# A change to a kernel

A Trainium2 kernel in raw Bass. Each change is traced through the code before it is run; then its result is given, and at the end why.

## The inputs

From the reference program:

~~~python
kernel_name = 'mk_vit_tower_d1_tok_img1024_r4_d50052'
~~~

The reference program's inputs, by name, type and shape:

~~~text
x: float32 [16, 256, 256, 1]
L0_tok_Wa: float32 [1024, 1]
L0_tok_ba: float32 [1]
L0_tok_Wd1: float32 [3072, 3]
L0_tok_bd1: float32 [3]
L0_tok_Wd2: float32 [12288, 3]
L0_tok_bd2: float32 [3]
L0_tok_Wd3: float32 [49152, 3]
L0_tok_bd3: float32 [3]
L0_attn_Wq: float32 [256, 256]
L0_attn_bq: float32 [256]
L0_attn_Wk: float32 [256, 256]
L0_attn_bk: float32 [256]
L0_attn_Wv: float32 [256, 256]
L0_attn_bv: float32 [256]
L0_ffn_w1: float32 [1024, 256]
L0_ffn_b1: float32 [1024]
L0_ffn_w2: float32 [256, 1024]
L0_ffn_b2: float32 [256]
~~~

## The kernel

This version passes the check below. Parts that the changes do not touch are left out, as marked.

~~~python
from contextlib import ExitStack
import concourse.bass as bass
from concourse import mybir
ALU = mybir.AluOpType
ACT = mybir.ActivationFunctionType
AX_X = mybir.AxisListType.X
F32 = mybir.dt.float32
BF16 = mybir.dt.bfloat16
FP16 = mybir.dt.float16
FP8 = mybir.dt.float8e4
I32 = mybir.dt.int32
P = 128
IMAGES = 16
PAIRS = IMAGES // 2
TOK = 256
E = 256
HEADS = 16
HD = E // HEADS
W = 64
HID = 4 * E
EPS = 1e-5
BIG = 3.0e38
PARTS = ((0, 0), (0, 1), (0, 2), (1, 0), (1, 1), (2, 0))
KROWS = HD * len(PARTS)
VW = HD + 1
XC = 8 * 128
D1, D2, D3, DA = 0, 768, 960, 1008
OFF = dict(load_h=-6, ln1_stats=-4, ln1_rstd=-3, ln1_norm=-2, n1_hi=-2, n1_lo=-1, tr1=0, qt=1, q_rest=3, q_mid=4,
           q_low=5, put_q=6, kt=3, k_rest=5, k_mid=6, k_low=7, put_k=8, get0=8, get1=12, sa=12, v=12, v_again=13, max0=16, mt0=18,
           max1=20, mt1=22, load_res=22, sb=20, pv=21, ae0=25, ae1=29, res=30, ln2_stats=31, ln2_rstd=32, ln2_norm=33,
           n2_hi=34, n2_lo=35, tr2=36, up0=37, up1=38, up2=39, up3=40, down=42, out_add=45, store=46)
TOFF = dict(x_load=-28, wave_cols=-23, wave_rows=-22, wave_2=-21, wave_3=-20, dot0=-21, dot1=-21, dot2=-18, dots_2=-18,
            dots_3=-17, sums=-17, logits=-16, expo=-15, gates=-15, scale_deep=-14, scale_1=-13, merge_3=-13, merge_2=-12,
            merge_lo=-11, merge_hi=-10, merge_even=-9, merge_odd=-8, h_store=-7)
FIRST_SLOT = min(TOFF.values())
FIRST_ROUND, LAST_ROUND = 3, 6
LAST_SLOT = 8 * (IMAGES - 1) + max(OFF.values())
W_GROUPS = (dict(max=-8, sum=-7, scale=-7, split=-6, matrices=(0, 3)),
            dict(max=20, sum=22, scale=22, split=24, matrices=(3, 4)))
WARM_UP = {20: 12}
W2_SLOT = 27
GENERAL = ((0, 0, "up3", 0), (0, 1, "tr1", 1), (1, 1, "qt", 0), (2, 0, "down", 1), (3, 0, "kt", 0), (4, 0, "tr2", 1),
           (4, 1, "v", 0), (5, 0, "up0", 1), (6, 0, "up1", 0), (7, 0, "up2", 1))
BANK = {name: bank for _, _, name, bank in GENERAL}
HI_LO = ((0, 0), (0, 1), (1, 0))
N_SCALE = 2.0 ** 11
W_TOP = 2.0 ** 14
W_LEAST = 2.0 ** -100
class Image:
    def __init__(self, r, c):
        self.r, self.c = r, c
        self.par = c % 2
        self.static = isinstance(r, int)
    def count(self, per, add=0):
        k = per * self.c + add
        return k if self.static else self.r * (2 * per) + k
    def half(self, per, add=0):
        k = per * (self.c // 2) + add
        return k if self.static else self.r * per + k
    def past(self, n):
        return not self.static or self.c >= n
    def back(self, n):
        return Image(self.r, self.c - n)
class Slot:
    def __init__(self, r, s):
        self.r, self.s = r, s
        self.static = isinstance(r, int)
    def image(self, off):
        c, rest = divmod(self.s - off, 8)
        if rest or (self.static and not 0 <= c < IMAGES):
            return None
        return Image(self.r, c)
    def stage(self, name):
        return self.image(OFF[name])
    def heads(self, name):
        for j in range(8):
            i = self.image(OFF[name] + j)
            if i is not None:
                yield i, j
    def pair(self, name):
        k, rest = divmod(self.s - TOFF[name], 16)
        if rest or (self.static and not 0 <= k < PAIRS):
            return None
        return Pair(self.r, k)
class Pair:
    def __init__(self, r, k):
        self.r, self.k = r, k
        self.static = isinstance(r, int)
    def count(self, per, add=0):
        k = per * self.k + add
        return k if self.static else self.r * per + k
    def index(self):
        return self.k if self.static else self.r + self.k
    def past(self, n):
        return not self.static or self.k >= n
def run_slots(engine, body):
    for s in range(FIRST_SLOT, 16 * FIRST_ROUND):
        body(Slot(0, s))
    with engine.Fori(FIRST_ROUND, LAST_ROUND) as r:
        for s in range(16):
            body(Slot(r, s))
    for s in range(16 * LAST_ROUND, LAST_SLOT + 1):
        body(Slot(0, s))
def build(nc, x, wqkv, w1, w2, wtok, small, rows, consts, bf16_ones, out):
    h_dram = nc.dram_tensor("h_dram", [IMAGES, TOK, E], F32, kind="Internal").ap()
    qk_dram = nc.dram_tensor("qk_dram", [2, 2, 3, E, TOK], BF16, kind="Internal").ap()
    with ExitStack() as ctx:
        def sb(name, shape, dt=F32):
            return ctx.enter_context(nc.sbuf_tensor(name, shape, dt))
        def ps(name, shape):
            return ctx.enter_context(nc.psum_tensor(name, shape, F32))
        def sem(name):
            return ctx.enter_context(nc.semaphore(name))
        wqkv_sb = sb("wqkv_sb", [P, 3, 2, E])
        w1_sb = sb("w1_sb", [P, 2, HID])
        wqkv_16 = sb("wqkv_16", [P, 2, 3, 2, E], FP16)
# ... lines 117 to 123 left out
        w2_q = sb("w2_q", [P, HID // P, E], FP8)
        wtok_sb = sb("wtok_sb", [P, 3 * DA + 16])
        small_sb = sb("small_sb", [P, 16])
        rows_sb = sb("rows_sb", [P, 2 * E + 10])
        consts_sb = sb("consts_sb", [P, 2 * P + 20])
        b2_q = sb("b2_q", [P, E], FP16)
        ident_bf = sb("ident_bf", [P, P], BF16)
        ident_16 = sb("ident_16", [P, P], FP16)
        minus_half = sb("minus_half", [P, 2])
        n_scale = sb("n_scale", [P, 2])
        eps = sb("eps", [P, 2])
        ident = consts_sb[:, 0:P]
        same_image = consts_sb[:, P:2 * P]
        logit_scale = consts_sb[:, 2 * P:2 * P + 10]
        gate_scale = consts_sb[:, 2 * P + 10:2 * P + 20]
        bq, bk, b1 = small_sb[:, 0:2], small_sb[:, 2:4], small_sb[:, 4:12]
        phantoms, floor = small_sb[:, 12:14], small_sb[:, 14:16]
        bv, b2, logit_bias = rows_sb[:, 0:E], rows_sb[:, E:2 * E], rows_sb[:, 2 * E:2 * E + 10]
        xb = sb("xb", [P, 8, P])
        low = sb("low", [P, 8, W])
        high = sb("high", [P, 8, W])
        merged = sb("merged", [P, 8, P])
        det = sb("det", [P, DA + 16])
        apx1 = sb("apx1", [P, 4, W])
        apx2 = sb("apx2", [P, 2, W // 2])
        dot_junk = sb("dot_junk", [P, 3 * DA + 16])
        dots = sb("dots", [P, 10])
        logit = sb("logit", [P, 10])
        logit_max = sb("logit_max", [P, 3])
        expo = sb("expo", [P, 10])
        gate_den = sb("gate_den", [P, 4])
        gate = sb("gate", [P, 10])
        apx3 = det[:, DA:DA + 16].rearrange("p (a b) -> p a b", a=1)
        def bands(at, rows_):
            n = rows_ * 16 * rows_
            return [det[:, at + b * n:at + (b + 1) * n].rearrange("p (a b) -> p a b", a=rows_) for b in range(3)]
        det1, det2, det3 = bands(D1, 4), bands(D2, 2), bands(D3, 1)
        h1 = sb("h1", [P, 2, 2, E])
        stats = sb("stats", [P, 2, 6])
        mean_var = sb("mean_var", [P, 2, 2])
        var_eps = sb("var_eps", [P, 2])
        rstd = sb("rstd", [P, 2])
        n1 = sb("n1", [P, 2, E])
        n1_16 = sb("n1_16", [P, 2, 2, E], FP16)
        n1t = sb("n1t", [P, 2, 2, 2, 6 * W], FP16)
        parts = [sb(f"parts_{t}", [P, 3, 2, TOK], BF16) for t in "qk"]
        rest = [sb(f"rest_{t}", [P, 2, TOK]) for t in "qk"]
        stack = [sb(f"stack_{t}", [KROWS + 1, 2, HEADS, TOK], BF16) for t in "qk"]
        vals = sb("vals", [P, 2, HEADS, 4 * VW])
        maxes = sb("maxes", [P, 2, 2, HEADS])
        neg_max = sb("neg_max", [P, 2, 2, HEADS], BF16)
        ghost_in = sb("ghost_in", [P, 2, 2, HEADS])
        ghost = sb("ghost", [P, 2, 2, HEADS])
        neg_max_row = sb("neg_max_row", [8, 2, TOK], BF16)
        probs = sb("probs", [P, 4, 320])
        den = sb("den", [P, 2, 8])
        rden = sb("rden", [P, 2, 8])
        att = sb("att", [P, 2, E])
        res = sb("res", [P, 2, 2, E])
        h2 = sb("h2", [P, 2, 2, E])
        stats2 = sb("stats2", [P, 2, 6])
        mean_var2 = sb("mean_var2", [P, 2, 2])
        var_eps2 = sb("var_eps2", [P, 2])
        rstd2 = sb("rstd2", [P, 2])
        n2 = sb("n2", [P, 2, E])
        n2_16 = sb("n2_16", [P, 2, 2, E], FP16)
        n2t = sb("n2t", [P, 2, 2, TOK], FP16)
        hid_q = sb("hid_q", [P, HID // P, TOK], FP8)
        mlp_q = sb("mlp_q", [P, 2, E], FP16)
        final = sb("final", [P, 2, E])
        ps_a = ps("ps_a", [P, 2, 512])
        ps_b = ps("ps_b", [P, 2, 512])
        ps_o = ps("ps_o", [P, 2, 512])
        ps_g = ps("ps_g", [P, 2, 512])
        row_ps = [ps_o[:, g, 384:512].bitcast(BF16)[0:8, :] for g in range(2)]
        w_sum_ps = ps_g[:, BANK["up1"], 0:4]
        sums_ps = ps_g[:, BANK["up3"], 0:10]
        w_in = sem("w_in")
        tok_w_in = sem("tok_w_in")
        const_in = sem("const_in")
        x_in = sem("x_in")
        h_stored = sem("h_stored")
        h1_in = [sem(f"h1_in{k}") for k in range(2)]
        res_in = [sem(f"res_in{k}") for k in range(2)]
        qk_put = [sem(f"qk_put{k}") for k in range(2)]
        qk_got = [[sem(f"qk_got{g}{k}") for k in range(2)] for g in range(2)]
        row_in = [[sem(f"row_in{g}{k}") for k in range(2)] for g in range(2)]
        stored = sem("stored")
        S = {n: sem(n) for n in (
            "vals_set", "w_ready", "w_abs_in", "w_sum_done", "w_scale_in", "w_hi", "w_lo",
            "cols_split", "waved", "waved_deep", "dotted", "sums_done", "logits_in", "logits_ok", "expo_done", "scaled", "scaled_deep", "merged",
            "stats1", "rstd1_ready", "n1_ready", "tr1_done", "n1t_ready", "qt_done", "kt_done",
            "q_full", "k_full", "q_high", "k_high", "n1_hi", "n1_lo", "n2_hi", "n2_lo", "scale1", "scale2", "q_rest", "k_rest", "q_mid", "k_mid", "q_low", "k_low",
            "v_done", "vals_in", "vals_ready", "sa_done", "max_done", "neg_max_ready", "mt_done", "row_ready", "ghost_ready",
            "sb_done", "exp_done", "pv_done", "att_half", "h2_ready", "stats2_ready", "rstd2_ready", "n2_ready",
            "tr2_done", "n2t_ready", "up_done", "relu_done", "down_done", "mlp_ready", "final_ready", "pool_step", "eps1", "eps2")}
        emptied = {"tr1": ("n1t_ready", 1, 0), "qt": ("q_full", 1, 0), "kt": ("k_full", 1, 0), "v": ("vals_in", 1, 0),
                   "tr2": ("n2t_ready", 1, 0),
                   "up0": ("relu_done", 4, 0), "up1": ("relu_done", 4, 1), "up2": ("relu_done", 4, 2),
                   "up3": ("relu_done", 4, 3), "down": ("mlp_ready", 1, 0)}
        def wait_bank(pe, slot, stage):
            bank = BANK[stage]
            order = [(s, n) for s, _, n, b in GENERAL if b == bank]
            at = [n for _, n in order].index(stage)
            for back in range(1, 60):
                turn, k = divmod(at - back, len(order))
                s8, name = order[k]
                when = slot.s - slot.s % 8 + 8 * turn + s8
                if slot.static and not 0 <= (when - OFF[name]) // 8 < IMAGES:
                    continue
                sem_name, per, add = emptied[name]
                pe.wait_ge(S[sem_name], Slot(slot.r, when).stage(name).count(per, add + 1))
                return
        def wait_all(engine, *waits):
            ready = [(semaphore, value if isinstance(value, int) else engine.to_reg(value)) for semaphore, value in waits]
            for semaphore, value in ready:
                engine.wait_ge(semaphore, value)
        def wavelet(engine, TT, slot, mine):
            def split_rows(lo, hi, dets, apx):
                TT(apx, lo[:, 0::2, :], lo[:, 1::2, :], ALU.add)
                TT(dets[0], lo[:, 0::2, :], lo[:, 1::2, :], ALU.subtract)
                TT(dets[1], hi[:, 0::2, :], hi[:, 1::2, :], ALU.add)
                return TT(dets[2], hi[:, 0::2, :], hi[:, 1::2, :], ALU.subtract)
            def split_cols(src, lo, hi):
                TT(lo, src[:, :, 0::2], src[:, :, 1::2], ALU.add)
                return TT(hi, src[:, :, 0::2], src[:, :, 1::2], ALU.subtract)
            def merge_rows(a, b, dst):
                TT(dst[:, 0::2, :], a, b, ALU.add)
                TT(dst[:, 1::2, :], a, b, ALU.subtract)
            def merge_cols(lo, hi, dst, op, odd):
                TT(dst[:, :, odd::2], lo, hi, op)
            lo2, hi2 = low[:, 0:4, 0:32], high[:, 0:4, 0:32]
            lo3, hi3 = low[:, 0:2, 0:16], high[:, 0:2, 0:16]
            if (p := slot.pair("wave_cols")) is not None and mine(p):
                engine.wait_ge(x_in, p.count(16, 16))
                if p.past(1):
                    engine.wait_ge(S["merged"], p.count(1))
                split_cols(xb[:], low[:], high[:]).then_inc(S["cols_split"], 1)
            if (p := slot.pair("wave_rows")) is not None and mine(p):
                engine.wait_ge(S["cols_split"], p.count(1, 1))
                split_rows(low[:], high[:], det1, apx1[:])
                engine.drain().then_inc(S["waved"], 1)
            if (p := slot.pair("wave_2")) is not None and mine(p):
                split_cols(apx1[:], lo2, hi2)
                engine.drain()
                split_rows(lo2, hi2, det2, apx2[:])
                engine.drain()
            if (p := slot.pair("wave_3")) is not None and mine(p):
                split_cols(apx2[:], lo3, hi3)
                engine.drain()
                split_rows(lo3, hi3, det3, apx3)
                engine.drain().then_inc(S["waved_deep"], 1)
            if (p := slot.pair("merge_3")) is not None and mine(p):
                engine.wait_ge(S["scaled_deep"], p.count(1, 1))
                merge_rows(apx3, det3[0], lo3)
# ... lines 279 to 282 left out
                engine.drain()
            if (p := slot.pair("merge_2")) is not None and mine(p):
                merge_rows(apx2[:], det2[0], lo2)
                merge_rows(det2[1], det2[2], hi2)
# ... lines 287 to 289 left out
                engine.drain()
            if (p := slot.pair("merge_lo")) is not None and mine(p):
                engine.wait_ge(S["scaled"], p.count(1, 1))
                merge_rows(apx1[:], det1[0], low)
            if (p := slot.pair("merge_hi")) is not None and mine(p):
                merge_rows(det1[1], det1[2], high)
                engine.drain()
            if (p := slot.pair("merge_even")) is not None and mine(p):
                if p.past(1):
                    engine.wait_ge(h_stored, p.count(64))
                merge_cols(low[:], high[:], merged, ALU.add, 0)
            if (p := slot.pair("merge_odd")) is not None and mine(p):
                merge_cols(low[:], high[:], merged, ALU.subtract, 1)
                engine.drain().then_inc(S["merged"], 1)
        with nc.Block() as block:
            @block.sync
            def _(sp):
                def load_tokens(dst, image, semaphore):
                    src = h_dram[image.c if image.static else image.r * 2 + image.c]
                    sp.dma_start(dst, src.rearrange("(b p) e -> p b e", p=P)).then_inc(semaphore, 16)
                def weights():
                    sp.dma_start(wtok_sb[:], wtok).then_inc(tok_w_in, 16)
                    sp.dma_start(consts_sb[:], consts).then_inc(const_in, 16)
                    sp.dma_start(small_sb[:], small).then_inc(w_in, 16)
                    sp.dma_start(rows_sb[:], rows).then_inc(const_in, 16)
                    sp.dma_start(wqkv_sb[:], wqkv).then_inc(w_in, 16)
                    for k in range(2):
                        sp.dma_start(stack[1][KROWS:KROWS + 1, k].rearrange("p h t -> p (h t)").bitcast(F32),
                                     bf16_ones[k:k + 1, :]).then_inc(w_in, 16)
                    sp.dma_start(w1_sb[:], w1).then_inc(w_in, 16)
                    sp.dma_start(w2_raw[:], w2).then_inc(w_in, 16)
                def body(slot):
# ... lines 322 to 361 left out
                    if (i := slot.stage("store")) is not None:
                        sp.wait_ge(S["final_ready"], i.count(1, 1))
                        dst = out[i.c if i.static else i.r * 2 + i.c]
                        sp.dma_start(dst, final[:]).then_inc(stored, 16)
                    if (p := slot.pair("x_load")) is not None:
                        if p.past(1):
                            sp.wait_ge(S["cols_split"], p.count(1))
                        sp.dma_start(xb[:], x[p.index()].rearrange("p (a b) -> p a b", a=8)).then_inc(x_in, 16)
                        if p.static and p.k == 0:
                            weights()
                run_slots(sp, body)
# ... lines 373 to 377 left out
            def _(pool):
# ... lines 379 to 382 left out
                def inverse_std(mv, ve, rs, chain, chain2, i, done):
                    nc.gpsimd.tensor_tensor(ve[:], mv[:, :, 1], eps[:], ALU.add).then_inc(chain, 1)
                    pool.wait_ge(chain, i.count(1, 1))
                    nc.gpsimd.tensor_tensor(ve[:], ve[:], minus_half[:], ALU.pow).then_inc(chain2, 1)
                    pool.wait_ge(chain2, i.count(1, 1))
                    nc.gpsimd.tensor_tensor(rs[:], ve[:], n_scale[:], ALU.mult).then_inc(done, 1)
                def body(slot):
# ... lines 390 to 394 left out
                    if (i := slot.stage("ln2_rstd")) is not None:
# ... lines 396 to 398 left out
                        inverse_std(mean_var2, var_eps2, rstd2, S["eps2"], S["scale2"], i, S["rstd2_ready"])
                    for t, name in enumerate("qk"):
                        if (i := slot.stage(f"{name}_low")) is not None:
                            pool.wait_ge(S[f"{name}_mid"], i.count(1, 1))
# ... lines 403 to 414 left out
                    if (i := slot.stage("out_add")) is not None:
# ... lines 416 to 418 left out
                        nc.gpsimd.tensor_tensor(final[:], mlp_q[:], h2[:, i.par], ALU.add).then_inc(S["final_ready"], 1)
                    wavelet(pool, nc.gpsimd.tensor_tensor, slot, lambda p: not (p.static and p.k == 0))
                run_slots(pool, body)
            @block.scalar
            def _(act):
                def body(slot):
                    def wait_up():
                        for n in range(4):
                            if (i := slot.stage(f"up{n}")) is not None:
                                act.wait_ge(S["up_done"], i.count(4, n + 1))
                                if n == 0 and i.past(1):
                                    act.wait_ge(S["down_done"], i.count(1))
                    if (p := slot.pair("expo")) is not None:
                        act.wait_ge(S["logits_ok"], p.count(1, 1))
                        nc.scalar.activation(expo[:], logit[:], ACT.Exp).then_inc(S["expo_done"], 1)
                    def row_out(g):
                        if (i := slot.stage(f"mt{g}")) is not None:
                            act.wait_ge(S["mt_done"], i.count(2, g + 1))
                            if i.past(1):
                                act.wait_ge(row_in[g][1 - i.par], i.back(1).half(16, 16))
                            nc.scalar.activation(neg_max_row[:, g, :], row_ps[g], ACT.Copy).then_inc(S["row_ready"], 1)
                    def qk_out(t):
                        bias = (bq, bk)[t]
                        name = "qk"[t]
                        if (i := slot.stage(f"{name}t")) is not None:
# ... lines 444 to 447 left out
                            for e in range(2):
                                last = nc.scalar.activation(rest[t][:, e, :], ps_g[:, BANK[f"{name}t"], e * TOK:(e + 1) * TOK],
                                                            ACT.Identity, bias=bias[:, e:e + 1],
                                                            scale=w_scale[:, 4 + t:5 + t])
                            last.then_inc(S[f"{name}_full"], 1)
                            act.wait_ge(S[f"{name}_full"], i.count(1, 1))
                            nc.scalar.activation(parts[t][:, 0], rest[t][:], ACT.Copy).then_inc(S[f"{name}_high"], 1)
                    def exponential(k):
                        for i, j in slot.heads("sb"):
                            h = 2 * j + k
                            act.wait_ge(S["sb_done"], i.count(HEADS, h + 1))
                            if i.past(1) or h >= 4:
                                act.wait_ge(S["pv_done"], i.count(HEADS, h - 3))
                            nc.scalar.activation(probs[:, h % 4, :], ps_b[:, h % 2, 0:320], ACT.Exp).then_inc(S["exp_done"], 1)
# ... lines 462 to 464 left out
                    if (i := slot.stage("tr2")) is not None:
                        act.wait_ge(S["tr2_done"], i.count(1, 1))
                        if i.past(1):
                            act.wait_ge(S["up_done"], i.count(4))
                        src = ps_g[:, BANK["tr2"], :].bitcast(FP16).rearrange("p (s e t) -> p s e t", s=2, e=2)
                        nc.scalar.activation(n2t[:], src, ACT.Copy).then_inc(S["n2t_ready"], 1)
                    wait_up()
                    exponential(1)
                    for n, bank in enumerate(BANK[f"up{k}"] for k in range(4)):
                        if (i := slot.stage(f"up{n}")) is not None:
                            for k in range(2):
                                f = 2 * n + k
                                last = nc.scalar.activation(hid_q[:, f, :], ps_g[:, bank, k * TOK:(k + 1) * TOK], ACT.Relu,
                                                            bias=b1[:, f:f + 1], scale=w_scale[:, 7:8], saturate=False)
                            last.then_inc(S["relu_done"], 1)
                    if (i := slot.stage("tr1")) is not None:
                        act.wait_ge(S["tr1_done"], i.count(1, 1))
                        if i.past(2):
                            act.wait_ge(S["v_done"], i.count(1, -1))
                        src = ps_g[:, BANK["tr1"], :].bitcast(FP16).rearrange("p (s e t) -> p s e t", s=2, e=2)
                        nc.scalar.activation(n1t[:, i.par, :, :, 0:TOK], src, ACT.Copy)
                        nc.scalar.activation(n1t[:, i.par, :, :, TOK:5 * W], src[:, :, :, 2 * W:3 * W],
                                             ACT.Copy).then_inc(S["n1t_ready"], 1)
                    qk_out(0)
                    qk_out(1)
                    for t, name in enumerate("qk"):
                        if (i := slot.stage(f"{name}_mid")) is not None:
                            act.wait_ge(S[f"{name}_rest"], i.count(1, 1))
# ... lines 493 to 502 left out
                    for n, src, dst in ((1, n1, n1_16), (2, n2, n2_16)):
                        if (i := slot.stage(f"n{n}_hi")) is not None:
# ... lines 505 to 507 left out
                            nc.scalar.activation(dst[:, 0], src[:], ACT.Copy).then_inc(S[f"n{n}_hi"], 1)
                    for n, group in enumerate(W_GROUPS):
                        if slot.static and slot.s == group["split"]:
                            act.wait_ge(S["w_scale_in"], n + 1)
                            for m in range(*group["matrices"]):
                                whole, split = (wqkv_sb[:, m], wqkv_16[:, 0, m]) if m < 3 else (w1_sb[:], w1_16[:, 0])
                                last = nc.scalar.activation(split, whole, ACT.Copy, scale=w_scale[:, m:m + 1])
                            last.then_inc(S["w_hi"], 1)
                run_slots(act, body)
            @block.vector
            def _(dve):
                V = nc.vector
                def weights_max(n, m0, m1):
                    if n == 0:
                        dve.wait_ge(w_in, 96)
                        V.memset(w_abs[:], 0.0)
                        V.memset(ones[:], 1.0)
                        V.tensor_copy(ident_bf[:], ident)
                        V.tensor_copy(ident_16[:], ident)
                        dve.drain()
                    flat = wqkv_sb[:].rearrange("p m k e -> p m (k e)") if n == 0 else w1_sb[:].rearrange("p k e -> p (k e)")
                    V.tensor_reduce(w_abs[:, m0:m1], flat, AX_X, ALU.max, apply_absolute_value=True)
                    dve.drain().then_inc(S["w_abs_in"], 1)
                def weights_scale(n, m0, m1):
                    dve.wait_ge(S["w_sum_done"], n + 1)
                    V.tensor_scalar(w_sum[:, m0:m1], w_sum_ps[:, m0:m1], W_LEAST, None, ALU.max)
                    dve.drain()
                    V.tensor_scalar(w_sum[:, m0:m1].bitcast(I32), w_sum[:, m0:m1].bitcast(I32), 0x7F800000, None,
# ... lines 536 to 541 left out
                    if n == 0:
                        V.tensor_scalar(w_scale[:, 4:5], w_scale[:, 4:5], float(HD) ** -0.5, None, ALU.mult)
                        V.tensor_scalar(bq, bq, float(HD) ** -0.5, None, ALU.mult)
                    dve.drain().then_inc(S["w_scale_in"], 1)
                def weights_lo(n, m0, m1):
                    dve.wait_ge(S["w_hi"], n + 1)
                    for m in range(m0, m1):
                        whole, hi, lo = ((wqkv_sb[:, m], wqkv_16[:, 0, m], wqkv_16[:, 1, m]) if m < 3 else
                                         (w1_sb[:], w1_16[:, 0], w1_16[:, 1]))
                        V.scalar_tensor_tensor(out=lo, in0=whole, scalar=w_scale[:, m:m + 1], in1=hi,
                                               op0=ALU.mult, op1=ALU.subtract)
                    dve.drain().then_inc(S["w_ready"], 1)
                def second_weights():
                    V.tensor_copy(w2_q[:], w2_raw[:], saturate=False)
                    V.tensor_copy(b2_q[:], b2)
                    dve.drain().then_inc(S["w_ready"], 1)
# ... lines 558 to 565 left out
                def body(slot):
                    wavelet(dve, V.tensor_tensor, slot, lambda p: p.static and p.k == 0)
                    def maximum(k):
                        for i, j in slot.heads("sa"):
                            h = 2 * j + k
                            dve.wait_ge(S["sa_done"], i.count(HEADS, h + 1))
                            V.tensor_reduce(maxes[:, i.par, :, h], ps_a[:, h % 2, 0:384].rearrange("p (b k) -> p b k", b=2),
                                            AX_X, ALU.max).then_inc(S["max_done"], 1)
                    maximum(0)
                    if (i := slot.stage("ln1_stats")) is not None:
# ... lines 576 to 589 left out
                    for o in range(3):
                        if (p := slot.pair(f"dot{o}")) is not None:
                            if o == 0:
                                if p.static and p.k == 0:
                                    dve.wait_ge(tok_w_in, 16)
                                dve.wait_ge(S["waved"], p.count(1, 1))
# ... lines 596 to 612 left out
                    if (p := slot.pair("logits")) is not None:
# ... lines 614 to 616 left out
                        l3 = logit[:, 0:9].rearrange("p (l o) -> p l o", l=3)
                        V.tensor_reduce(logit_max[:], l3, AX_X, ALU.max)
                        V.tensor_scalar(logit[:, 9:10], logit[:, 9:10], -1.0, None, ALU.mult)
                        dve.drain()
# ... lines 621 to 645 left out
                    for g in range(2):
                        if (i := slot.stage(f"max{g}")) is not None:
                            hs = slice(8 * g, 8 * g + 8)
                            dve.wait_ge(S["max_done"], i.count(HEADS, 8 * g + 8))
                            if g == 0 and i.past(2):
                                dve.wait_ge(S["mt_done"], i.count(2, -2))
                            for b in range(2):
                                V.tensor_scalar(neg_max[:, i.par, b, hs], maxes[:, i.par, b, hs], floor[:, b:b + 1], -1.0,
                                                ALU.max, ALU.mult)
                            dve.drain()
                            V.tensor_scalar(ghost_in[:, i.par, :, hs], neg_max[:, i.par, :, hs], 0.0, None,
                                            ALU.min).then_inc(S["neg_max_ready"], 1)
                    for g in range(2):
                        if (i := slot.stage(f"ae{g}")) is not None:
                            dve.wait_ge(S["pv_done"], i.count(HEADS, 8 * g + 8))
                            dve.wait_ge(S["ghost_ready"], i.count(1, 1))
                            if g == 0 and i.past(1):
                                dve.wait_ge(S["h2_ready"], i.count(1))
                            o = ps_o[:, g, 0:8 * 2 * VW].rearrange("p (h b d) -> p b h d", h=8, b=2)
# ... lines 665 to 690 left out
                    if (i := slot.stage("down")) is not None:
# ... lines 692 to 694 left out
                        for b in range(2):
                            last = V.tensor_tensor(mlp_q[:, b], ps_g[:, BANK["down"], b * E:(b + 1) * E], b2_q[:], ALU.add)
                        last.then_inc(S["mlp_ready"], 1)
                    maximum(1)
                    for t, name in enumerate("qk"):
                        if (i := slot.stage(f"{name}_rest")) is not None:
                            dve.wait_ge(S[f"{name}_high"], i.count(1, 1))
                            V.tensor_tensor(rest[t][:], rest[t][:], parts[t][:, 0], ALU.subtract).then_inc(S[f"{name}_rest"], 1)
                    if (i := slot.stage("v")) is not None:
                        dve.wait_ge(S["v_done"], i.count(1, 1))
                        if i.past(2):
                            dve.wait_ge(S["pv_done"], i.count(HEADS, -HEADS))
                        for b in range(2):
                            last = V.scalar_tensor_tensor(
                                out=vals[:, i.par, :, b * VW:b * VW + HD],
                                in0=ps_g[:, BANK["v"], b * E:(b + 1) * E].rearrange("p (h d) -> p h d", d=HD),
                                scalar=w_scale[:, 6:7], in1=bv.rearrange("p (h d) -> p h d", d=HD), op0=ALU.mult, op1=ALU.add)
                        last.then_inc(S["vals_in"], 1)
                    if (p := slot.pair("sums")) is not None:
                        dve.wait_ge(S["sums_done"], p.count(1, 1))
                        if p.static and p.k == 0:
                            dve.wait_ge(const_in, 32)
                        V.tensor_tensor(logit[:], sums_ps, logit_scale, ALU.mult).then_inc(S["logits_in"], 1)
                    if slot.static:
                        for n, group in enumerate(W_GROUPS):
                            for when, step in (("max", weights_max), ("scale", weights_scale), ("split", weights_lo)):
                                if slot.s == group[when]:
                                    step(n, *group["matrices"])
                        if slot.s == W2_SLOT:
                            second_weights()
                run_slots(dve, body)
            @block.tensor
            def _(pe):
                mm = nc.tensor.matmul
                def general(stage):
                    return ps_g[:, BANK[stage], :]
                def transposes(src, dst):
                    dst = dst.bitcast(FP16).rearrange("p (s e b t) -> p s e b t", s=2, e=2, b=2)
                    for part in range(2):
                        for e in range(2):
                            for b in range(2):
                                last = nc.tensor.transpose(dst[:, part, e, b, :], src[:, part, b, e * P:(e + 1) * P], ident_16[:])
                    return last
                def product(dst, weights, tokens):
                    for n, (a, b) in enumerate(HI_LO):
                        for k in range(2):
                            last = mm(dst, weights(a, k), tokens(b, k), start=(n + k == 0), stop=(n == len(HI_LO) - 1 and k == 1))
                    return last
                def scores_by_query(i, h):
                    q, k, dst = stack[0][0:KROWS, i.par, h, :], stack[1][0:KROWS, i.par, h, :], ps_a[:, h % 2, :]
                    mm(dst[:, 0:128], q[:, 0:128], k[:, 0:128], start=True, stop=True)
                    mm(dst[W:P, 128:192], q[:, 64:128], k[:, 128:192], start=True, stop=True)
                    mm(dst[:, 192:320], q[:, 128:256], k[:, 128:256], start=True, stop=True)
                    mm(dst[W:P, 320:384], q[:, 192:256], k[:, 64:128], start=True, stop=True).then_inc(S["sa_done"], 1)
                def scores_by_key(i, h):
                    q, k, dst = stack[0][:, i.par, h, :], stack[1][:, i.par, h, :], ps_b[:, h % 2, :]
                    mm(dst[:, 0:128], k[:, 0:128], q[:, 0:128], start=True, stop=True)
                    mm(dst[:, 128:256], k[:, 128:256], q[:, 128:256], start=True, stop=True)
                    mm(dst[0:W, 256:320], k[:, 128:192], q[:, 64:128], start=True, stop=True)
                    mm(dst[W:P, 256:320], k[:, 64:128], q[:, 192:256], start=True, stop=True).then_inc(S["sb_done"], 1)
                def attend(i, h):
                    pr, v = probs[:, h % 4, :], vals[:, i.par, h, :]
                    dst = ps_o[:, h // 8, (h % 8) * 2 * VW:(h % 8 + 1) * 2 * VW]
                    mm(dst[:, 0:VW], pr[:, 0:128], v[:, 0:VW], start=(h % 8 == 0), stop=False, skip_group_check=True)
                    mm(dst[:, VW:2 * VW], pr[:, 128:256], v[:, VW:2 * VW], start=False, stop=False, skip_group_check=True)
                    mm(dst[W:P, :], pr[:, 256:320], v[:, 2 * VW:4 * VW], start=False, stop=True,
                       skip_group_check=True).then_inc(S["pv_done"], 1)
                def body(slot):
                    if slot.static and slot.s in WARM_UP:
                        for n in range(WARM_UP[slot.s]):
                            mm(ps_b[:, 1, :], ident_16[:], wqkv_16[:, 0, n % 3].rearrange("p k e -> p (k e)"), start=True, stop=True)
                    for n, group in enumerate(W_GROUPS):
                        if slot.static and slot.s == group["sum"]:
                            pe.wait_ge(S["w_abs_in"], n + 1)
                            if n == 1:
                                wait_bank(pe, slot, "up1")
                            mm(w_sum_ps, ones[:], w_abs[:], start=True, stop=True).then_inc(S["w_sum_done"], 1)
                        if slot.static and slot.s == group["split"] + 1:
                            pe.wait_ge(S["w_scale_in"], n + 1)
                    def heads(j8):
                        for i, j in slot.heads("sb"):
                            h = 2 * j + j8
                            if h % 8 == 0:
                                pe.wait_ge(row_in[h // 8][i.par], i.half(16, 16))
                            if i.past(1) or h >= 2:
                                pe.wait_ge(S["exp_done"], i.count(HEADS, h - 1))
                            if not i.past(2) and h == 0:
                                pe.wait_ge(w_in, 96)
                            scores_by_key(i, h)
                        for i, j in slot.heads("sa"):
                            h = 2 * j + j8
                            if h % 8 == 0:
                                pe.wait_ge(qk_got[h // 8][i.par], i.half(96, 96))
                            if i.past(1) or h >= 2:
                                pe.wait_ge(S["max_done"], i.count(HEADS, h - 1))
                            else:
                                pe.wait_ge(S["vals_set"], 1)
                            scores_by_query(i, h)
                        for i, j in slot.heads("pv"):
                            h = 2 * j + j8
                            if h == 0:
                                pe.wait_ge(S["vals_ready"], i.count(1, 1))
                            if h % 8 == 0:
                                pe.wait_ge(S["row_ready"], i.count(2, h // 8 + 1))
                            pe.wait_ge(S["exp_done"], i.count(HEADS, h + 1))
                            attend(i, h)
                    def wait_down():
                        if (i := slot.stage("down")) is not None:
                            pe.wait_ge(S["relu_done"], i.count(4, 4))
                            wait_bank(pe, slot, "down")
                    wait_down()
                    heads(0)
                    for g in range(2):
                        if (i := slot.stage(f"mt{g}")) is not None:
                            pe.wait_ge(S["neg_max_ready"], i.count(2, g + 1))
                            if i.past(1):
                                pe.wait_ge(S["att_half"], i.count(2, g - 1))
                            for b in range(2):
                                last = nc.tensor.transpose(row_ps[g][:, b * P:(b + 1) * P],
                                                           neg_max[:, i.par, b, 8 * g:8 * g + 8], ident_bf[:])
                            last.then_inc(S["mt_done"], 1)
                    if (p := Slot(slot.r, slot.s - 1).pair("sums")) is not None:
                        pe.wait_ge(S["logits_in"], p.count(1, 1))
                    stages = [(place, name) for s8, place, name, _ in GENERAL if (slot.s - s8) % 8 == 0]
                    if stages[0][0] == 1:
                        heads(1)
                    for n, (place, name) in enumerate(stages):
                        if n == 1:
                            heads(1)
                        i = slot.stage(name)
                        if i is None:
                            continue
                        g = general(name)
                        if name == "tr1":
                            pe.wait_ge(S["n1_lo"], i.count(1, 1))
                            wait_bank(pe, slot, name)
                            if not i.past(1):
                                pe.wait_ge(S["w_ready"], 1)
                            transposes(n1_16, g).then_inc(S["tr1_done"], 1)
                        elif name in ("qt", "kt"):
                            t = "qk".index(name[0])
                            pe.wait_ge(S["n1t_ready"], i.count(1, 1))
                            wait_bank(pe, slot, name)
                            for e in range(2):
                                dst = g[:, e * TOK:(e + 1) * TOK]
                                if t == 0:
                                    def tokens(part, k):
                                        return n1t[:, i.par, part, k, 0:TOK]
                                else:
                                    dst = dst.rearrange("p (b t) -> p b t", b=2)
                                    def tokens(part, k):
                                        return n1t[:, i.par, part, k, :].rearrange("p (a t) -> p a t", a=2)[:, :, 0:P]
                                last = product(dst, lambda part, k: wqkv_16[:, part, t, k, e * P:(e + 1) * P], tokens)
                            last.then_inc(S[f"{name}_done"], 1)
                        elif name == "v":
                            wait_bank(pe, slot, name)
                            for b, at in ((0, 0), (1, 3 * W)):
                                last = product(g[:, b * E:(b + 1) * E], lambda part, k: n1t[:, i.par, part, k, at:at + P],
                                               lambda part, k: wqkv_16[:, part, 2, k, :])
                            last.then_inc(S["v_done"], 1)
                        elif name == "tr2":
                            pe.wait_ge(S["n2_lo"], i.count(1, 1))
                            if not i.past(1):
                                pe.wait_ge(S["w_ready"], 3)
                            wait_bank(pe, slot, name)
                            transposes(n2_16, g).then_inc(S["tr2_done"], 1)
                        elif name in ("up0", "up1", "up2", "up3"):
                            n = int(name[2])
                            pe.wait_ge(S["n2t_ready"], i.count(1, 1))
                            wait_bank(pe, slot, name)
                            for f in (2 * n, 2 * n + 1):
                                last = product(g[:, (f % 2) * TOK:(f % 2 + 1) * TOK],
                                               lambda part, k: w1_16[:, part, k, f * P:(f + 1) * P],
                                               lambda part, k: n2t[:, part, k, :])
                            last.then_inc(S["up_done"], 1)
                        else:
                            for b in range(2):
                                for f in range(HID // P):
                                    last = mm(g[:, b * E:(b + 1) * E], hid_q[:, f, b * P:(b + 1) * P], w2_q[:, f, :],
                                              start=(f == 0), stop=(f == HID // P - 1))
                            last.then_inc(S["down_done"], 1)
                    if len(stages) == 1 and stages[0][0] == 0:
                        heads(1)
                    if (p := slot.pair("sums")) is not None:
                        if p.static and p.k == 0:
                            pe.wait_ge(const_in, 32)
                        pe.wait_ge(S["dotted"], p.count(1, 1))
                        wait_bank(pe, Slot(slot.r, slot.s + 1), "up3")
                        mm(sums_ps, same_image, dots[:], start=True, stop=True).then_inc(S["sums_done"], 1)
                run_slots(pe, body)
def kernel(x, L0_tok_Wa, L0_tok_ba, L0_tok_Wd1, L0_tok_bd1, L0_tok_Wd2, L0_tok_bd2, L0_tok_Wd3, L0_tok_bd3,
           L0_attn_Wq, L0_attn_bq, L0_attn_Wk, L0_attn_bk, L0_attn_Wv, L0_attn_bv,
           L0_ffn_w1, L0_ffn_b1, L0_ffn_w2, L0_ffn_b2):
    import numpy as np
    import concourse.bacc as bacc
    from concourse.bass_utils import run_bass_kernel_spmd
    def a(v):
        return np.asarray(v)
    strips = np.concatenate([np.arange(0, 16), np.arange(24, 32), np.arange(16, 24)])
    pixels = a(x).reshape(PAIRS, 2, 32, 8, 2, P)[:, :, strips].transpose(0, 1, 4, 2, 3, 5).reshape(PAIRS, P, XC)
    def band_weights(wd, rows_):
        w = a(wd).reshape(3, 32, rows_, 2, 16 * rows_, 3)[:, strips].transpose(5, 3, 1, 0, 2, 4)
        return w.reshape(3, 64, 3 * 16 * rows_ * rows_)
# ... lines 898 to 902 left out
    def k_major(w):
        return a(w).T.reshape(-1, P, w.shape[0]).transpose(1, 0, 2)
    def by_partition(v):
        return a(v).reshape(-1, P).T
    def on_all(v):
        return np.broadcast_to(a(v)[None], (P, v.shape[0]))
    def feature_major(w):
        return a(w).reshape(2, 8, HD, -1).transpose(0, 2, 1, 3).reshape(a(w).shape)
# ... lines 911 to 922 left out
    bf16_ones = np.full((2, HEADS * TOK // 2), 0x3F803F80, np.uint32).view(np.float32)
    host = dict(x=pixels, wqkv=wqkv, w1=k_major(L0_ffn_w1), w2=k_major(L0_ffn_w2), wtok=wtok, small=small, rows=rows,
                consts=consts, bf16_ones=bf16_ones)
    host = {k: np.ascontiguousarray(v) for k, v in host.items()}
    nc = bacc.Bacc("TRN2", target_bir_lowering=False, num_devices=1)
    aps = {k: nc.dram_tensor(k, v.shape, mybir.dt.from_np(v.dtype), kind="ExternalInput").ap() for k, v in host.items()}
    out = nc.dram_tensor("out", [IMAGES, P, 2, E], F32, kind="ExternalOutput").ap()
# ... lines 930 to 934 left out
~~~

## The check

Each version is built for the chip and then run in the instruction-level simulator with its race detector on. The run must end, and the outputs must be finite and agree with the reference within bounds. A version can fail by a data race, a semaphore race, a deadlock, NaN or inf, wrong values, a read of memory that it has not written, or a refusal by the build. The simulator fills memory that was never written with NaN and refuses most reads of bytes that still belong to an earlier tile. The race detector takes semaphore waits and drains, with what follows from them, as order. Queue order serves between TensorE's matmuls and transposes, except in the row-tile case below; on another engine it does not order a compute instruction's write after an earlier compute instruction's read, whatever the distance. It also counts as data races, when nothing orders them, two engines on one PSUM bank and 32-partition quadrant, reads included; two matmuls from different row tiles of one tiling mode into one bank and quadrant; and two Pool instructions in which different Q7 cores both read or both write the same 16 partitions, the cores being counted from each operand's start partition. A wait on an engine's compute instruction covers its earlier compute instructions. Most reads of SBUF or PSUM bytes last written under another tensor's name are refused, padding included.

## Change 1, to the kernel above

~~~diff
--- before.py
+++ after.py
@@ -36,9 +36,9 @@
 FIRST_ROUND, LAST_ROUND = 3, 6
 LAST_SLOT = 8 * (IMAGES - 1) + max(OFF.values())
 W_GROUPS = (dict(max=-8, sum=-7, scale=-7, split=-6, matrices=(0, 3)),
-            dict(max=20, sum=22, scale=22, split=24, matrices=(3, 4)))
+            dict(max=22, sum=24, scale=24, split=26, matrices=(3, 4)))
 WARM_UP = {20: 12}
-W2_SLOT = 27
+W2_SLOT = 30
 GENERAL = ((0, 0, "up3", 0), (0, 1, "tr1", 1), (1, 1, "qt", 0), (2, 0, "down", 1), (3, 0, "kt", 0), (4, 0, "tr2", 1),
            (4, 1, "v", 0), (5, 0, "up0", 1), (6, 0, "up1", 0), (7, 0, "up2", 1))
 BANK = {name: bank for _, _, name, bank in GENERAL}
@@ -769,8 +769,6 @@
                             if n == 1:
                                 wait_bank(pe, slot, "up1")
                             mm(w_sum_ps, ones[:], w_abs[:], start=True, stop=True).then_inc(S["w_sum_done"], 1)
-                        if slot.static and slot.s == group["split"] + 1:
-                            pe.wait_ge(S["w_scale_in"], n + 1)
                     def heads(j8):
                         for i, j in slot.heads("sb"):
                             h = 2 * j + j8
@@ -813,6 +811,9 @@
                                 last = nc.tensor.transpose(row_ps[g][:, b * P:(b + 1) * P],
                                                            neg_max[:, i.par, b, 8 * g:8 * g + 8], ident_bf[:])
                             last.then_inc(S["mt_done"], 1)
+                    for n, group in enumerate(W_GROUPS):
+                        if slot.static and slot.s == group["scale"] + 1:
+                            pe.wait_ge(S["w_scale_in"], n + 1)
                     if (p := Slot(slot.r, slot.s - 1).pair("sums")) is not None:
                         pe.wait_ge(S["logits_in"], p.count(1, 1))
                     stages = [(place, name) for s8, place, name, _ in GENERAL if (slot.s - s8) % 8 == 0]
~~~

### Trace

1. The hunks in order.
 - `W_GROUPS[1]`: max 20→22, sum 22→24, scale 22→24, split 24→26. It touches `w_abs`, `w_sum_ps` (`ps_g` bank `BANK["up1"]` = 0, columns 0:4), `w_scale`, `w1_16`, and semaphores `w_abs_in`, `w_sum_done`, `w_scale_in`, `w_hi`, `w_ready`.
 - `W2_SLOT` 27→30: `w2_q`, `b2_q`, `w_ready`.
 - Tensor queue: the `w_scale_in` wait at the top of slot split+1 is removed.
 - Tensor queue: the same wait is added at slot scale+1, after the `mt` transposes and before the general stages.

2. Group 0 and the moved wait. Its slots stay -8, -7, -7, -6. The wait moves from the top of slot -5 to slot -6. VectorE increments `w_scale_in` to 1 in slot -7, after `w_sum_done` >= 1, which TensorE posts in slot -7 after `w_abs_in` >= 1. `weights_max(0)` needs `w_in` >= 96: small, wqkv, two ones rows, w1 and w2 give 6 × 16 = 96, all issued in slot -28. Does any bank 0 matmul slip between slot -7 and the wait? The nearest are `sums` in slot -1 and `qt` in slot 1, both later. Closed by `pe.wait_ge(S["w_scale_in"], n + 1)`, now earlier than before.

3. Group 1, moved wait. Old place: split+1 = 25, at the top. New place: scale+1 = 25, after `heads(0)`. The first bank 0 general stage in slot 25 is `qt` (image (25-1)/8 = 3), which comes after the new wait. In slot 24 itself, however, `up3` sits at s8 = 0: OFF 40, image -2, so nothing is issued. `sums` for TOFF -17 falls in slots -17, -1, 15, 31, none of them 24. So no TensorE write to bank 0 lands between the sum matmul and the new wait. `heads` writes `ps_a`, `ps_b` and `ps_o` only.

4. Group 1, the sum matmul in slot 24. TensorE runs `pe.wait_ge(S["w_abs_in"], 2)`; VectorE posts that in slot 22 with `weights_max(1, 3, 4)`. Then `wait_bank(pe, slot, "up1")` follows. Which stage does it name from slot 24?
 - Bank 0 order by s8: up3 (0), qt (1), kt (3), v (4), up1 (6). `at` = 4.
 - back = 1: `divmod(3, 5)` gives turn 0, k = 3, so `v` with s8 = 4.
 - `when = slot.s - slot.s % 8 + 8 * turn + s8` = 24 - 0 + 0 + 4 = 28.
 - The skip test: (28 - 12) // 8 = 2, inside 0..15, so it does not continue.
 - The wait is `vals_in` >= `Slot(0, 28).stage("v").count(1, 1)` = 1·2 + 1 = 3.

5. The old value for comparison. From slot 22: 22 - 6 + 4 = 20, image 1, `vals_in` >= 2, a stage already issued in slot 20. The function takes the eight-slot group of the calling slot and assumes the caller stands at s8 = 6 of that group. Slot 24 stands at 0 of the next group, so the named stage is four slots ahead.

6. Can `vals_in` reach 3 before TensorE passes? Its printed increment is VectorE's `last.then_inc(S["vals_in"], 1)` in `slot.stage("v")`, one per image: image 0 in slot 12, image 1 in slot 20, image 2 in slot 28. The third follows `dve.wait_ge(S["v_done"], i.count(1, 1))` = 3. `v_done` is raised to 3 only by TensorE's `v` stage in slot 28, behind the stuck wait in the same queue. The Trainium skill says each engine has its own instruction stream and meets others only through semaphores, so the wait is not bypassed. TensorE holds in slot 24; VectorE holds no later than `weights_scale`, at `dve.wait_ge(S["w_sum_done"], 2)`, which that same blocked matmul would post. The ring is closed on every schedule.

7. Could another increment of `vals_in` exist in the left-out lines? The name is the emptied mark for `v` at one per image, and the passing kernel relies on that count; the printed code has one increment site. The unseen part of `body` is not needed for the argument.

8. Remaining places. `second_weights` in slot 30 makes `w_ready` 3 after `weights_lo(1)` in slot 26 makes it 2; the consumer `tr2` for image 0 is in slot 36 and waits for 3. ACT's split in slot 26 waits for `w_scale_in` >= 2. VectorE's rewrite of `w_abs[:, 3:4]` in slot 22 follows `w_sum_done` >= 1 taken in slot -7. These orders hold on paper but lie past or beside the stuck wait. Before slot 24 only VectorE's maximum in slot 22 and the earlier wait in slot -6 differ, and neither drops an order.

9. Forecast: the run should stop in slot 24, with TensorE waiting for `vals_in` >= 3, which only its own slot 28 can bring about. That is certain on every schedule, and no race was found ahead of it. A deadlock is expected.

Verdict before the run: it deadlocks (chance of passing: 2 in 100).

### Result

The version deadlocked.

~~~text
DeadlockException: Deadlock detected!
simulate(): machine quiescent with 12 timeline(s) still parked — deadlock:
  Core 0: PE waits for DVE, DVE waits for PE.
  The program has branches, so an instruction said to be still to come may never run.
  Core 0: PE is stuck at I-4629 (Matmult, kernel.py:771): vals_in (Sem162) is 2 and must be >= 3. DVE I-3059 (TensorScalarPtr, kernel.py:708) would add 1, but comes 50 instructions after I-2993, where DVE is stuck; 9 more instructions would add to it.
  Core 0: DVE is stuck at I-2993 (TensorReduce, kernel.py:572): sa_done (Sem164) is 24 and must be >= 25. PE I-4641 (Matmult, kernel.py:748) would add 1, but comes 10 instructions after I-4629, where PE is stuck; 167 more instructions would add to it.
  Core 0: PL is stuck at I-801 (EventSemaphore, just before kernel.py:384): stats1 (Sem138) is 4 and must be >= 5. DVE I-3048 (BNStatsAggregate, kernel.py:581) would add 1, but comes 42 instructions after I-2993, where DVE is stuck; 7 more instructions would add to it.
  Core 0: ACT is stuck at I-1392 (EventSemaphore, just before kernel.py:461): sb_done (Sem170) is 8 and must be >= 9. PE I-4635 (Matmult, kernel.py:754) would add 1, but comes 5 instructions after I-462
~~~

## Trying a fix

Steps 4 to 6 found this: PE's line, stuck at kernel.py:771, has vals_in 2 and needs 3, the count that wait_bank names from slot 24. The repair can name the place before up3, whose last issued predecessor is v in slot 20, count 2.

~~~diff
--- before.py
+++ after.py
@@ -768,5 +768,5 @@
                             pe.wait_ge(S["w_abs_in"], n + 1)
                             if n == 1:
-                                wait_bank(pe, slot, "up1")
+                                wait_bank(pe, slot, "up3")
                             mm(w_sum_ps, ones[:], w_abs[:], start=True, stop=True).then_inc(S["w_sum_done"], 1)
                     def heads(j8):
~~~

From up3 in slot 24 the walk skips up1, image -2, and reaches v in slot 20: vals_in >= 2, already reachable. It still orders the sum matmul after the last reader of bank 0, and the wait in slot 25 holds qt back until the scale is read. The main remaining risk is a left-out allocation or use of w2_raw that slot 30 disturbs. The printed orders hold, so a pass is likely. Chance of passing: 89 in 100.

The patched version passed the check.

The run confirms that `wait_bank(pe, slot, "up3")` lets the later schedule finish; the patched version was not run on a chip. It cures the fault: the wait names the bank's last issued stage. No overlap or part of the change is given up, and no order beyond need is added. The risk put on left-out lines about `w2_raw` was a guess, and nothing in the check bore it out.

## Why change 1 failed

A queue may not wait for an increment that depends on its own later instructions; the rule comes from the code and the message. Slot 22 protected the passing kernel: there "up1" named a stage already issued. A chip would hang as well, as the Trainium skill's page on hangs names unsatisfiable semaphore waits as a cause (not run).

The trace in hindsight. The forecast was right, by the true cause. Step 6 names `weights_scale` only as a latest point; VectorE stopped earlier in the same slot, in `maximum(0)`, because the next `sa_done` comes from `heads(0)` behind the stuck matmul.

Step 8 is false in "only VectorE's maximum in slot 22 and the earlier wait in slot -6 differ". Slot 20 also loses `weights_max(1, 3, 4)`, and slot 22 loses the sum matmul with its wait and `weights_scale`. This does not touch the finding.

Step 7's doubt is settled as far as it matters: the message's next adder of `vals_in` is the printed `v` instruction. Step 8's orders past slot 24 were not reached by the failing run; the patched version ran through them and passed.

To carry over. When a step is moved to another slot and calls a helper that computes its wait from the caller's slot and a stage name, recompute the stage that it names, and check that its increment does not depend on later instructions of the waiting queue.
